# A change to a kernel

A Trainium2 kernel in raw Bass. Each change is traced through the code before it is run; then its result is given, and at the end why.

## The inputs

From the reference program:

~~~python
kernel_name = 'mk_decoder_postln_d1_seqx_r4_7a6ce6'
~~~

The reference program's inputs, by name, type and shape:

~~~text
x: float32 [4, 512, 256]
ctx_1024: float32 [4, 512, 256]
L0_attn_Wq: float32 [256, 256]
L0_attn_bq: float32 [256]
L0_attn_Wk: float32 [256, 256]
L0_attn_bk: float32 [256]
L0_attn_Wv: float32 [256, 256]
L0_attn_bv: float32 [256]
L0_attn_Wo: float32 [256, 256]
L0_attn_bo: float32 [256]
L0_xattn_Wq: float32 [256, 256]
L0_xattn_bq: float32 [256]
L0_xattn_Wk: float32 [256, 256]
L0_xattn_bk: float32 [256]
L0_xattn_Wv: float32 [256, 256]
L0_xattn_bv: float32 [256]
L0_xattn_Wo: float32 [256, 256]
L0_xattn_bo: float32 [256]
L0_ffn_gate_w: float32 [256, 8]
L0_ffn_gate_b: float32 [8]
L0_ffn_w1: float32 [8, 256, 1024]
L0_ffn_b1: float32 [8, 1024]
L0_ffn_w2: float32 [8, 1024, 256]
L0_ffn_b2: float32 [8, 256]
L0_ffn_ws1: float32 [256, 1024]
L0_ffn_bs1: float32 [1024]
L0_ffn_ws2: float32 [1024, 256]
L0_ffn_bs2: float32 [256]
~~~

## The kernel

This version passes the check below. Parts that the changes do not touch are left out, as marked.

~~~python
from contextlib import ExitStack
import concourse.bass as bass
from concourse import mybir
F = mybir.dt.float32
FR = mybir.dt.float32r
I32 = mybir.dt.int32
# ... lines 7 to 12 stand in the diff
NT = S // P
KD = D // P
E, HID = 8, 1024
NH = HID // P
HEADS, DH = 16, 16
HALF = HEADS // 2
PT_BANK = (0, 1, 4, 5)
QK_BANK = (6, 4, 7, 5)
UNITS = 16
SCALE1 = 1.0 / 16.0
# ... lines 23 to 26 left out
LOOPS = (TILES - 4) // 2
REST = 2 + 2 * LOOPS
SLOTS = TILES * P
CT = 2 * P
CHUNKS = T // CT
EARLY = 4
WARM = 24
WARM_B = 16
WARM_G = 5
WARM_E = 20
# ... lines 37 to 44 stand in the diff
          w1_d, b1T_d, w2_d, b2_d, ws1_d, bs1T_d, ws2_d, bs2_d, out_d):
    ctx = ExitStack()
    with ctx:
        def sb(name, shape, dt=F, stack=ctx):
            return stack.enter_context(nc.sbuf_tensor(name, shape, dt))
        def sem(name):
# ... lines 51 to 57 stand in the diff
        zero = sb("zero", [P, 1, 1])
        causal = sb("causal", [P, P])
        brow = sb("brow", [P, 3, D])
        bcol = sb("bcol", [P, 5, KD])
        logits = sb("logits", [P, B * NT, E])
        half_pow = sb("half_pow", [P, NT])
        stats = sb("stats", [P, NT, 6])
        mv = sb("mv", [P, 2, NT, 2])
        rstd = sb("rstd", [P, 2, NT])
        var_eps = sb("var_eps", [P, 2, NT])
# ... lines 68 to 70 left out
        pad_end = sb("pad_end", [P, TILES, 2])
        att = ExitStack()
        W_s = [sb("w1_s", [P, 4, 2, KD, D], FR, att)]
        q_stack = sb("q_stack", [P, HEADS, S], FR, att)
        W_s.append(sb("w2_s", [P, 4, 2, KD, D], FR, att))
        k_stack = sb("k_stack", [P, HEADS // 2, S], FR, att)
        a_s = sb("a_s", [P, 2, KD, S], FR, att)
        c_s = sb("c_s", [P, 2, KD, S], FR, att)
        q_s = sb("q_s", [P, KD, 2, S], FR, att)
        k_s = sb("k_s", [P, KD, 2, S], FR, att)
# ... lines 81 to 86 stand in the diff
        c_raw = sb("c_raw", [P, KD, S], F, att)
        v_wait = c_raw[:, :, :].rearrange("p k t -> p (k t)").rearrange("p (n d) -> p n d", n=NT)
        res = sb("res", [P, 2, NT, D], F, att)
        v_aug = sb("v_aug", [P, NT, HEADS, 32], F, att)
        pT = sb("pT", [P, 2, 2, 768], F, att)
        probs = pT[:, :, :, :].rearrange("p a b c -> p (a b c)")[:, 0:NT * S].rearrange(
            "p (n k) -> p n k", n=NT)
        pT_flat = pT[:, :, :, :].rearrange("p a b c -> p (a b c)")
        x2T = pT_flat[:, 0:KD * S].rearrange("p (k t) -> p k t", k=KD)
        lgT = pT_flat[:, KD * S:KD * S + P]
        raw2 = v_aug[:, :, :, :].rearrange("p a b c -> p (a b c)").rearrange(
            "p (w k n) -> p w k n", w=4, k=KD)
        attn = sb("attn", [P, NT, D], F, att)
        mx = sb("mx", [P, NT, HALF, 3], F, att)
        ncross = sb("ncross", [P, NT, HALF], F, att)
        dloc = sb("dloc", [P, 2, NT, HALF], F, att)
        wloc = sb("wloc", [P, NT, HALF], F, att)
        cw = sb("cw", [P, 4, NT, HALF], F, att)
        cmb = sb("cmb", [P, NT, HALF, DH], F, att)
        nmax = sb("nmax", [P, NT], F, att)
        den = sb("den", [P, 2, NT], F, att)
        turned = ExitStack()
        oT = sb("oT", [P, 2, 2, S], F, turned)
# ... lines 110 to 112 left out
        q1_s = sb("q1_s", [P, 2, KD, S], FR, att)
        att.close()
# ... lines 115 to 159 left out
        sb("kept", [P, EW], F, fin)
        yl = sb("yl", [P, B, NT, 2, D], F, fin)
        stats_f = sb("stats_f", [P, B, NT, 6], F, fin)
        mean_f = sb("mean_f", [P, B, NT, 2], F, fin)
        var_f, rstd_f, bias_f = (sb(n, [P, B, NT], F, fin) for n in ("var_f", "rstd_f", "bias_f"))
        fo = sb("fo", [P, B, NT, D], F, fin)
        fin.close()
        ps = ctx.enter_context(nc.psum_tensor("ps", [P, 8, 512], F))
        names = """x_in w1_in w2_in w1_hi w1_lo wvo_ps bvo_ps bvo bq_set b_in x_raw_in c_raw_in wsplit wsplit_hi consts consts2 masks xbo pad_set pad_out
          xa_hi xa_lo qk1_ps qk1_hi qk1_lo v1_ps v1_hi v1_lo s1_ps s1_max s1_exp p1_den
# ... lines 170 to 175 stand in the diff
          ws_hi ws1_lo ws2_lo sx_out sxT_ps sxT_out sx_hi sx_lo sh_ps sh_out sh_hi sh_lo sy_ps sy_out x_sum
          xT_ps xT_out meta_in h_ps h_out hT_ps hT_out y_ps y_sum y_out y_idx
          f_x f_x0 f_step f_var f_pow f_bias f_out o_sent
          """.split()
# ... lines 180 to 187 stand in the diff
            for n, (a, b) in enumerate(PARTS):
                m = nc.tensor.matmul(out, lhs(a), rhs(b), start=first and n == 0,
                                     stop=last and n == 2, skip_group_check=check)
            return m
        @block.sync
        def _(sp):
            for i in range(4):
                sp.dma_start(raw1[:, i, :, :], w_d[i].rearrange("(k p) n -> p k n", p=P)).then_inc(s["w1_in"], 16)
            sp.dma_start(x_raw[:, :, :], xT_d[:, 0:S].rearrange("(k p) t -> p k t", p=P)).then_inc(s["x_raw_in"], 16)
            sp.dma_start(bcol[:, :, :].rearrange("p i k -> p (i k)"), bcol_d).then_inc(s["b_in"], 16)
            sp.dma_start(brow[:, :, :], brow_d.partition_broadcast(P)).then_inc(s["b_in"], 16)
            sp.dma_start(gate_w[:, :, :], gate_w_d.rearrange("(k p) e -> p k e", p=P)).then_inc(s["b_in"], 16)
            sp.dma_start(gate_b[:, :], gate_b_d.rearrange("(p o) -> p o", o=1)).then_inc(s["b_in"], 16)
            for i in range(4):
                sp.dma_start(raw2[:, i, :, :], w_d[4 + i].rearrange("(k p) n -> p k n", p=P)).then_inc(s["w2_in"], 16)
            for b in range(B):
                sp.dma_start(X[:, NT * b:NT * b + NT, :],
                             x_d[b * S:(b + 1) * S, :].rearrange("(n p) d -> p n d", p=P)).then_inc(s["x_in"], 16)
            sp.dma_start(c_raw[:, :, :], cT_d[:, 0:S].rearrange("(k p) t -> p k t", p=P)).then_inc(s["c_raw_in"], 16)
            sp.wait_ge(s["pad_set"], 4)
# ... lines 208 to 233 stand in the diff
                             augT[:, :].bitcast(F)).then_inc(s["aug_in"], 16)
            def body(b, first, last):
                nb = (b + 1) % B
                if first:
                    sp.wait_ge(s["masks"], 1)
# ... lines 239 to 247 stand in the diff
                        .then_inc(s["x_raw_in"], 16)
                else:
                    sp.wait_ge(s["w1_ps"], 2 * B)
                    sp.dma_start(ws[:, 0:KD * HID].rearrange("p (k n) -> p k n", k=KD),
                                 ws1_d.rearrange("(k p) n -> p k n", p=P)).then_inc(s["ws_in"], 16)
                    sp.dma_start(ws[:, KD * HID:].rearrange("p (k n) -> p k n", k=NH),
                                 ws2_d.rearrange("(k p) n -> p k n", p=P)).then_inc(s["ws_in"], 16)
                aug_rows(b, 0)
# ... lines 256 to 272 stand in the diff
            body(B - 1, False, True)
            sp.wait_ge(s["lgT_out"], B)
            sp.wait_ge(s["x_kept"], 2 * B)
            sp.wait_ge(s["pad_out"], 32)
            sp.dma_start(b1T[:, 0:NH], bs1T_d).then_inc(s["eb_in"], 16)
            sp.dma_start(b1T[:, NH:], b1T_d).then_inc(s["eb_in"], 16)
            sp.dma_start(b2b[:, 0, :], bs2_d.partition_broadcast(P)).then_inc(s["eb_in"], 16)
            sp.dma_start(b2b[:, 1:, :], b2_d.partition_broadcast(P)).then_inc(s["eb_in"], 16)
            def load_expert(e):
# ... lines 282 to 311 left out
            for b in range(B):
                sp.dma_start(yl[:, b, :, :, :],
                             pair_out[2 * b * S:2 * (b + 1) * S, :].rearrange("(n p k) d -> p n k d", p=P, k=2))\
                    .then_inc(yl_in[b], 16)
            for b in range(B):
                sp.wait_ge(s["f_out"], b + 1)
                sp.dma_start(out_d[b * S:(b + 1) * S, :].rearrange("(n p) d -> p n d", p=P),
# ... lines 319 to 321 left out
        def _(pool):
            def split(dst, src, free, hi, lo, n):
                for sem_, value in free:
                    pool.wait_ge(s[sem_], value)
                nc.gpsimd.tensor_tensor(dst[:, 0, :, :], src[:, :, :], zero[:, :, :].broadcast_to([P, KD, S]), ALU.add)\
                    .then_inc(s[hi], 1)
                pool.wait_ge(s[hi], n + 1)
                nc.gpsimd.tensor_tensor(dst[:, 1, :, :], src[:, :, :], dst[:, 0, :, :].bitcast(F), ALU.subtract)\
                    .then_inc(s[lo], 1)
            nc.gpsimd.memset(zero[:, :, :], 0.0).then_inc(s["zeroed"], 1)
            pool.wait_ge(s["zeroed"], 1)
            split(a_s, x_raw, (("x_raw_in", 16),), "xa_hi", "xa_lo", 0)
            nc.gpsimd.memset(ident[:, :], 0.0).then_inc(s["consts"], 1)
            nc.gpsimd.memset(causal[:, :], 0.0).then_inc(s["consts"], 1)
            nc.gpsimd.memset(half_pow[:, :], -0.5).then_inc(s["consts"], 1)
            pool.wait_ge(s["consts"], 3)
            nc.gpsimd.affine_select(out=ident[:, :], in_=ident[:, :], compare_op=ALU.not_equal, fill=1.0,
                                    base=0, pattern=[[-1, P]], channel_multiplier=1).then_inc(s["consts"], 1)
            nc.gpsimd.affine_select(out=causal[:, :], in_=causal[:, :], compare_op=ALU.is_ge, fill=NEG,
                                    base=0, pattern=[[-1, P]], channel_multiplier=1).then_inc(s["consts"], 1)
# ... lines 342 to 347 stand in the diff
            pool.wait_ge(s["pad_set"], 3)
            nc.gpsimd.tensor_copy(pad_end[:, :, 0], pad_no[:, :]).then_inc(s["pad_set"], 1)
            pool.wait_ge(s["w2_in"], 16 * 4)
            for i in range(4):
                nc.gpsimd.tensor_copy(W_s[1][:, i, 0, :, :], raw2[:, i, :, :]).then_inc(s["wsplit_hi"], 1)
            for i in range(4):
                pool.wait_ge(s["wsplit_hi"], i + 1)
                nc.gpsimd.tensor_tensor(W_s[1][:, i, 1, :, :], raw2[:, i, :, :],
                                        W_s[1][:, i, 0, :, :].bitcast(F), ALU.subtract).then_inc(s["wsplit"], 1)
# ... lines 357 to 363 left out
            nc.gpsimd.memset(q_stack[:, :, :].bitcast(F), 0.0).then_inc(s["masks"], 1)
            nc.gpsimd.memset(mx[:, :, :, :], -NEG).then_inc(s["masks"], 1)
            pool.wait_ge(s["wsplit"], 4)
            nc.gpsimd.memset(v_aug[:, :, :, :], 0.0).then_inc(s["masks"], 1)
            pool.wait_ge(s["masks"], 3)
            nc.gpsimd.memset(v_aug[:, :, :, DH:DH + 1], 1.0).then_inc(s["masks"], 1)
# ... lines 370 to 376 left out
            def norm_x2(g, c):
                pool.wait_ge(s["ln_pow"], c + 1)
                rows = res[:, 1, :, :]
                nc.gpsimd.tensor_tensor(rows, rows, mv[:, 1, :, 0:1].broadcast_to([P, NT, D]), ALU.subtract)\
                    .then_inc(s["x2_sub"], 1)
                pool.wait_ge(s["x2_sub"], g + 1)
                nc.gpsimd.tensor_tensor(rows, rows, rstd[:, 1, :].unsqueeze(2).broadcast_to([P, NT, D]), ALU.mult)\
# ... lines 384 to 387 left out
            def body(b, first, last):
# ... lines 389 to 393 left out
                nc.gpsimd.tensor_tensor(v_aug[:, :, :, 0:DH], v_wait.rearrange("p n (h d) -> p n h d", d=DH),
                                        brow[:, 1:2, :].rearrange("p o (h d) -> p o h d", d=DH)
                                        .broadcast_to([P, NT, HEADS, DH]), ALU.add)\
# ... lines 397 to 412 left out
            pool.wait_ge(s["masks"], 4)
# ... lines 414 to 495 left out
        def _(act):
            def copy(out, in_, name):
                nc.scalar.activation(out, in_, ACT.Copy).then_inc(s[name], 1)
            def copy_bias(out, in_, bias, name):
                nc.scalar.activation(out, in_, ACT.Identity, bias=bias).then_inc(s[name], 1)
            def aug_rows(a, free):
# ... lines 502 to 504 left out
                copy(augT[:, :], ps[0:4 * HALF, 3, :], "augT_out")
            def glue_and_attention1(g, n, a, free):
# ... lines 507 to 515 left out
                if g is not None:
                    act.wait_ge(s["cb_out"], 2 * g + 1)
# ... lines 518 to 532 left out
                def turned(i):
                    act.wait_ge(s["pt_ps"], NT * n + i + 1)
                    at = i * (i + 1) // 2
                    copy(pT_s[:, 0, at:at + i + 1, :],
# ... lines 537 to 546 left out
            def gate_rows(g, bank):
                act.wait_ge(s["g_ps"], g + 1)
                copy(x2T, ps[:, bank:bank + 2, :], "g_out")
            def gate_logits(g, bank):
                act.wait_ge(s["lg_ps"], g + 1)
                copy_bias(lgT, ps[:, bank, 0:P], gate_b[:, 0:1], "lg_out")
            def project2(b, c, g):
                def projected(j):
                    dst, blk = (k_s, q_s)[j % 2], j // 2
                    act.wait_ge(s["qk2_ps"], 4 * b + j + 1)
                    copy_bias(dst[:, blk, 0, :], ps[:, QK_BANK[j], :], bcol[:, 4 - j % 2, blk:blk + 1], "qk2_hi")
# ... lines 558 to 561 left out
                if c is not None:
                    for away in k_away + q_away:
                        act.wait_ge(away, 16 * b)
                projected(0)
                if c is not None:
                    aug_rows(c + 1, True)
                projected(1)
                if c is not None:
                    if g is not None:
                        act.wait_ge(s["cb_out"], c)
                    local_weight(c, 0)
                if g is not None:
# ... lines 574 to 579 stand in the diff
                    copy(v_wait[:, 2 * i:2 * i + 2, :], ps[:, 6 + i, :].rearrange("p (n d) -> p n d", n=2), "v2_out")
            def half(a, c):
                if c is not None:
                    for u in range(UNITS):
                        m, i = u // 2, (u // 2) % NT
                        w = 2 * P * len(side_blocks(i))
                        bank = 2 if a is None and u % 2 else 4
                        at = 2 * UNITS * c + 2 * u
                        act.wait_ge(s["b_ps"], at + 1)
                        if m >= 2:
                            act.wait_ge(s["pv_done"], 8 * c + m - 1)
                        nc.scalar.activation(pT[:, m % 2, u % 2, 0:2 * P], ps[:, bank, 256:512], ACT.Exp, scale=SCALE2)\
                            .then_inc(s["b_exp"], 1)
                        act.wait_ge(s["b_ps"], at + 2)
                        nc.scalar.activation(pT[:, m % 2, u % 2, 2 * P:2 * P + w], ps[:, bank + 1, 0:w], ACT.Exp,
                                             scale=SCALE2).then_inc(s["b_exp"], 1)
# ... lines 596 to 601 left out
            def local_weight(c, h):
                nc.scalar.activation(wloc[:, :, :], dloc[:, h, :, :], ACT.Exp, scale=-SCALE2).then_inc(s["w_exp"], 1)
            def body(b, first, last):
# ... lines 605 to 609 left out
                else:
                    gate_rows(b - 1, 0)
                    aug_rows(2 * b + 1, True)
                    act.wait_ge(s["cb_out"], 2 * b)
# ... lines 614 to 627 left out
            def x_rows(c):
                nc.scalar.activation(xs[:, :, :], X[:, bass.ds(2 * c, 2), :], ACT.Copy).then_inc(s["sx_out"], 1)
# ... lines 630 to 664 left out
            def expert_tiles(table_expert):
# ... lines 666 to 677 left out
                def weight(t, q):
# ... lines 679 to 682 left out
                    nc.scalar.activation(yw[:, q, :], ysum[:, q, :], ACT.Copy, scale=meta[:, bass.ds(t, 1), 1])\
# ... lines 684 to 702 left out
            for b in range(B):
                act.wait_ge(s["f_bias"], b + 1)
                for n in range(NT):
                    last = nc.scalar.activation(fo[:, b, n, :], fo[:, b, n, :], ACT.Identity,
                                                scale=rstd_f[:, b, n:n + 1], bias=bias_f[:, b, n:n + 1])
                last.then_inc(s["f_out"], 1)
        @block.vector
        def _(dve):
            def lo_of(out, full, hi, name):
                nc.vector.tensor_tensor(out, full, hi.bitcast(F), ALU.subtract).then_inc(s[name], 1)
            def lo_of_bias(out, full, bias, hi, name):
                nc.vector.scalar_tensor_tensor(out=out, in0=full, scalar=bias, in1=hi.bitcast(F),
# ... lines 715 to 717 left out
            qk_hi = W_s[0][:, 0:2, 0, :, :].rearrange("p w k n -> p w (k n)")
            for i, scale in enumerate((SCALE1, 1.0)):
                nc.vector.tensor_scalar(qk_hi[:, i, :], qk[:, i, :], scale, None, ALU.mult).then_inc(s["w1_hi"], 1)
            for i, scale in enumerate((SCALE1, 1.0)):
                dve.wait_ge(s["w1_hi"], i + 1)
                nc.vector.scalar_tensor_tensor(out=W_s[0][:, i, 1, :, :].rearrange("p k n -> p (k n)"), in0=qk[:, i, :],
                                               scalar=scale, in1=qk_hi[:, i, :].bitcast(F),
                                               op0=ALU.mult, op1=ALU.subtract).then_inc(s["w1_lo"], 1)
            dve.wait_ge(s["b_in"], 64)
            nc.vector.tensor_scalar(bcol[:, 0, :], bcol[:, 0, :], SCALE1, None, ALU.mult).then_inc(s["bq_set"], 1)
            dve.wait_ge(s["wvo_ps"], 1)
            vo_hi = W_s[0][:, 2, 0, :, :].rearrange("p k n -> p (k n)")
            nc.vector.tensor_copy(vo_hi, ps[:, 0, :]).then_inc(s["w1_hi"], 1)
            dve.wait_ge(s["w1_hi"], 3)
            lo_of(W_s[0][:, 2, 1, :, :].rearrange("p k n -> p (k n)"), ps[:, 0, :], vo_hi, "w1_lo")
# ... lines 733 to 738 stand in the diff
                    last.then_inc(s["ln_step"], 1)
            def norm_var(c, slot):
                at = 3 * c
                dve.wait_ge(s["ln_step"], at + 1)
                nc.vector.memset(var_eps[:, slot, :], 0.0)
                for n in range(NT):
                    last = nc.vector.bn_aggr(mv[:, slot, n, :], stats[:, n, :])
                last.then_inc(s["ln_step"], 1)
                dve.wait_ge(s["ln_step"], at + 2)
                nc.vector.tensor_scalar(var_eps[:, slot, :], mv[:, slot, :, 1], EPS, None, ALU.add).then_inc(s["ln_step"], 1)
            def norm_x1(n, c):
                if n == 0:
                    dve.wait_ge(s["ln_pow"], c + 1)
                last = nc.vector.tensor_scalar(res[:, 0, n, :], res[:, 0, n, :], mv[:, 0, n, 0:1], rstd[:, 0, n:n + 1],
                                               ALU.subtract, ALU.mult)
# ... lines 754 to 775 left out
            def residual1(b):
                dve.wait_ge(s["p1_den"], b + 1)
                for i in range(NT):
                    if i % 2 == 0:
                        dve.wait_ge(s["w1_ps"], 2 * b + i // 2 + 1)
                    last = nc.vector.scalar_tensor_tensor(
                        out=res[:, 0, i, :], in0=ps[:, i // 2, (i % 2) * D:(i % 2 + 1) * D], scalar=den[:, 1, i:i + 1],
                        in1=X[:, bass.ds(NT * b + i, 1), :].rearrange("p o d -> p (o d)"), op0=ALU.mult, op1=ALU.add)
                last.then_inc(s["ln_res"], 1)
            def glue_and_attention1(g, n, kept):
# ... lines 786 to 810 left out
                def turned(i):
                    dve.wait_ge(s["pt_hi"], NT * n + i + 1)
                    at = i * (i + 1) // 2
                    lo_of(pT_s[:, 1, at:at + i + 1, :],
                          ps[:, PT_BANK[i], 0:(i + 1) * P].rearrange("p (j q) -> p j q", q=P),
                          pT_s[:, 0, at:at + i + 1, :], "pt_lo")
# ... lines 817 to 836 left out
            def gates(b, bank):
                dve.wait_ge(s["lgT_ps"], b + 1)
                nc.vector.tensor_copy(logits[:, bass.ts(b, NT), :],
                                      ps[:, bank, P:2 * P].rearrange("p (n e) -> p n e", e=32)[:, :, 0:E]).then_inc(s["lgT_out"], 1)
            def project2(b, g, c):
                def projected(j):
                    t, blk = (k_s, q_s)[j % 2], j // 2
                    dve.wait_ge(s["qk2_hi"], 4 * b + j + 1)
                    lo_of_bias(t[:, blk, 1, :], ps[:, QK_BANK[j], :], bcol[:, 4 - j % 2, blk:blk + 1], t[:, blk, 0, :],
                               "qk2_lo")
                dve.wait_ge(s["x1_hi"], b + 1)
                lo_of(a_s[:, 1, :, :], ps[:, 4:6, :], a_s[:, 0, :, :], "x1_lo")
                projected(0)
                projected(1)
                if c is not None:
                    if g is None:
                        dve.wait_ge(s["pad_out"], 32)
                    combine(c, 0)
                if g is not None:
# ... lines 856 to 861 stand in the diff
            def half(a, c, h, ln=None):
                if a is not None:
                    for u in range(UNITS):
                        p, n = u // NT, u % NT
                        k0, nb = max(n - 1, 0), 3 if 0 < n < NT - 1 else 2
                        r0 = k0 - n + 1
                        dve.wait_ge(s["a_ps"], UNITS * a + u + 1)
                        nc.vector.tensor_reduce(mx[:, n, 2 * p:2 * p + 2, r0:r0 + nb],
                                                ps[:, 2 * (u % 2):2 * (u % 2) + 2, 0:nb * P].rearrange("p h (b k) -> p h b k", k=P),
# ... lines 871 to 875 left out
                    at = 3 * a
# ... lines 877 to 879 left out
                    dve.wait_ge(s["a_red"], UNITS * a + UNITS)
                    nc.vector.tensor_reduce(ncross[:, :, :], mx[:, :, :, :], AX, ALU.min).then_inc(s["aug_step"], 1)
                    dve.wait_ge(s["aug_step"], at + 1)
                    nc.vector.tensor_tensor(dloc[:, h, :, :], mx[:, :, :, 1], ncross[:, :, :], ALU.subtract)
                    nc.vector.tensor_copy(by_pair(aug[:, :, 0, :]), ncross4).then_inc(s["aug_step"], 1)
                    dve.wait_ge(s["aug_step"], at + 2)
                    nc.vector.tensor_tensor(by_pair(aug[:, :, 1, :]), ncross4, by_pair(aug[:, :, 0, :]).bitcast(F), ALU.subtract)
                    nc.vector.tensor_copy(by_pair(aug[:, :, 2, :]), dloc4).then_inc(s["aug_step"], 1)
                    dve.wait_ge(s["aug_step"], at + 3)
# ... lines 889 to 894 left out
            def combine(c, h):
                def part(k, lo, hi):
                    x = ps[:, 0:NT, :].rearrange("p n (c g j d) -> p n c (g j) d", c=2, g=2, j=4)
                    return x[:, :, k, :, lo:hi]
                l_loc = part(0, DH, DH + 1).rearrange("p n j o -> p n (j o)")
                l_side = part(1, DH, DH + 1).rearrange("p n j o -> p n (j o)")
                at = 6 * c
                k = [0]
                def link(ins):
                    k[0] += 1
                    ins.then_inc(s["cb_step"], 1)
                    dve.wait_ge(s["cb_step"], at + k[0])
# ... lines 907 to 909 left out
                link(nc.vector.tensor_tensor(cw[:, 0, :, :], wloc[:, :, :], l_loc, ALU.mult))
                link(nc.vector.tensor_tensor(cw[:, 1, :, :], cw[:, 0, :, :], l_side, ALU.add))
                link(nc.vector.reciprocal(cw[:, 2, :, :], cw[:, 1, :, :]))
                link(nc.vector.tensor_tensor(cw[:, 0, :, :], wloc[:, :, :], cw[:, 2, :, :], ALU.mult))
                nc.vector.tensor_tensor(cmb[:, :, :, :], part(1, 0, DH),
                                        cw[:, 2, :, :].unsqueeze(3).broadcast_to([P, NT, HALF, DH]), ALU.mult)
                link(nc.vector.tensor_tensor(cw[:, 1, :, :], cw[:, 0, :, :], cw[:, 3, :, :], ALU.add))
                av = attn[:, :, h * P:(h + 1) * P].rearrange("p n (j d) -> p n j d", d=DH)
                link(nc.vector.tensor_tensor(av, part(0, 0, DH),
                                             cw[:, 1, :, :].unsqueeze(3).broadcast_to([P, NT, HALF, DH]), ALU.mult))
                nc.vector.tensor_tensor(av, av, cmb[:, :, :, :], ALU.add).then_inc(s["cb_out"], 1)
# ... lines 921 to 938 left out
            dve.wait_ge(s["masks"], 2)
# ... lines 940 to 986 left out
            for src, m, i, oh in ((logits, "m1", "i1", "oh1"), (R["lg2"], "m2", "i2", "oh2")):
                link(nc.vector.tensor_reduce(r1[m][:, :], src[:, :, :], AX, ALU.max))
                link(tt(R["t0"][:, :, :], src[:, :, :], bc(r1[m]), ALU.is_equal))
                link(tt(R["t0"][:, :, :], R["t0"][:, :, :], desc, ALU.mult))
                link(nc.vector.tensor_reduce(r1[i][:, :], R["t0"][:, :, :], AX, ALU.max))
                link(tt(R[oh][:, :, :], desc, bc(r1[i]), ALU.is_equal))
                if m == "m1":
                    link(nc.vector.scalar_tensor_tensor(out=R["lg2"][:, :, :], in0=R["oh1"][:, :, :], scalar=NEG,
                                                        in1=logits[:, :, :], op0=ALU.mult, op1=ALU.add))
# ... lines 996 to 1009 left out
            link(nc.vector.tensor_tensor_scan(end_e[:, :], one_e[:, :], nt_e[:, :], 0.0, ALU.mult, ALU.add))
            link(tt(beg_e[:, :], end_e[:, :], nt_e[:, :], ALU.subtract))
            link(nc.vector.tensor_scalar(beg_e[:, :], beg_e[:, :], float(P), None, ALU.mult))
# ... lines 1013 to 1015 left out
            for oh, sl in (("oh1", "s1"), ("oh2", "s2")):
                link(tt(R["t0"][:, :, :], R[oh][:, :, :], R["pos"][:, :, :], ALU.mult))
# ... lines 1018 to 1025 left out
            link(tt(r1["g2"][:, :], r1["e2"][:, :], r1["g1"][:, :], ALU.mult))
            for k, (g, sl) in enumerate((("g1", "s1"), ("g2", "s2"))):
# ... lines 1028 to 1092 left out
            def bias(b):
                dve.wait_ge(s["f_pow"], b + 1)
                nc.vector.scalar_tensor_tensor(out=bias_f[:, b, :], in0=mean_f[:, b, :, 0], scalar=-1.0,
                                               in1=rstd_f[:, b, :], op0=ALU.mult, op1=ALU.mult).then_inc(s["f_bias"], 1)
# ... lines 1097 to 1102 left out
        def _(pe):
            def keep_clock(n, w=None, bank=5):
                w = W_s[1][:, 0, 0, :, :].rearrange("p k n -> p (k n)") if w is None else w
                for _ in range(n):
                    nc.tensor.matmul(ps[:, bank, :], w[:, 0:P], w, start=True, stop=True)
            def turn(bank, src, name):
                for n in range(NT):
                    for k in range(KD):
                        m = nc.tensor.transpose(ps[:, bank + k, n * P:(n + 1) * P], src(n)[:, k * P:(k + 1) * P], ident[:, :])
# ... lines 1112 to 1114 left out
            def rows_of(bank, src, w, i, name, half=None):
                for n in range(NT) if half is None else range(2 * half, 2 * half + 2):
                    for k in range(KD):
                        m = mm3(pe, ps[:, bank + n // 2, (n % 2) * D:(n % 2 + 1) * D],
                                lambda l: src[:, l, k, n * P:(n + 1) * P], lambda l: w[:, i, l, k, :],
# ... lines 1120 to 1122 left out
            def aug_rows(a):
                pe.wait_ge(s["aug_ready"], a + 1)
                for n in range(NT):
                    m = nc.tensor.transpose(ps[0:4 * HALF, 3, n * P:(n + 1) * P],
                                            aug[:, n, :, :].rearrange("p r h -> p (r h)").bitcast(F), ident[:, :])
                m.then_inc(s["augT_ps"], 1)
            def glue_and_attention1(g, n, a, c, done):
                w = W_s[0]
# ... lines 1131 to 1154 left out
                if c is not None:
                    turn_out(c, a)
                    if n is None:
                        keep_clock(WARM)
# ... lines 1159 to 1164 left out
                if g is not None:
                    pe.wait_ge(s["cb_out"], 2 * g + 2)
# ... lines 1167 to 1171 left out
                if g is not None:
                    turn(2, lambda r: attn[:, r, :], "at_ps")
                    if n is None:
                        keep_clock(WARM // 2)
                if n is not None:
                    pe.wait_ge(s["qk1_lo"], 4 * n + 4)
                    if isinstance(n, int) and n == 0:
                        pe.wait_ge(s["consts"], 7)
# ... lines 1180 to 1186 left out
                if g is not None:
                    pe.wait_ge(s["at_lo"], g + 1)
                    rows_of(2, a_s, W_s[1], 3, "w2_ps")
                    if n is None:
                        keep_clock(WARM)
                if n is not None:
                    pe.wait_ge(s["v1_lo"], 2 * n + 2)
                    for i in range(NT):
                        pe.wait_ge(s["s1_exp"], NT * n + i + 1)
                        for j in range(i + 1):
                            m = nc.tensor.transpose(ps[:, PT_BANK[i], j * P:(j + 1) * P], probs[:, i, j * P:(j + 1) * P],
                                                    ident[:, :])
# ... lines 1199 to 1206 left out
                    if g is None:
                        keep_clock(WARM, w[:, 0, 0, :, :].rearrange("p k n -> p (k n)"))
                if g is not None and n is not None:
                    keep_clock(WARM_G)
                pe.wait_ge(s["ln_res"], done)
            def gate_logits(g, bank):
                pe.wait_ge(s["g_out"], g + 1)
                for k in range(KD):
                    for n in range(NT):
                        m = nc.tensor.matmul(ps[32 * n:32 * n + E, bank, 0:P], gate_w[:, k, :], x2T[:, k, n * P:(n + 1) * P],
                                             start=k == 0, stop=k == KD - 1, skip_group_check=True)
                m.then_inc(s["lg_ps"], 1)
            def gates(g, bank):
                pe.wait_ge(s["lg_out"], g + 1)
                nc.tensor.transpose(ps[:, bank, P:2 * P], lgT, ident[:, :]).then_inc(s["lgT_ps"], 1)
            def project2(b, c, g):
                w = W_s[1]
                def projected(j):
                    src, blk = (c_s, a_s)[j % 2], j // 2
                    for k in range(KD):
                        m = mm3(pe, ps[:, QK_BANK[j], :], lambda l: w[:, 1 - j % 2, l, k, blk * P:(blk + 1) * P],
                                lambda l: src[:, l, k, :], k == 0, k == KD - 1)
# ... lines 1229 to 1233 left out
                if g is not None:
                    pe.wait_ge(s["a_red"], UNITS * (c + 2))
# ... lines 1236 to 1243 left out
                pe.wait_ge(s["x1_lo"], b + 1)
                projected(1)
                if c is not None:
                    if g is not None:
                        pe.wait_ge(s["g_out"], g + 1)
                    turn_out(c, c + 1)
                if g is not None:
                    pe.wait_ge(s["qk2_lo"], 4 * b + 2)
                    gate_logits(g, 4)
                projected(2)
# ... lines 1254 to 1265 stand in the diff
                def pv_local(m):
                    g, i = m // NT, m % NT
                    pe.wait_ge(s["b_exp"], 2 * (UNITS * c + 2 * m + 2) - 1)
                    if i == 0 and (full or g):
                        pe.wait_ge(s["oc_out"], 2 * c + g)
                    for j in range(4):
                        nc.tensor.matmul(ps[32 * j:32 * j + 32, 6, i * P:(i + 1) * P],
                                         v_aug[:, i, hc * HALF + 4 * g + j, :],
                                         pT[:, m % 2, j // 2, (j % 2) * P:(j % 2 + 1) * P],
                                         start=True, stop=True, skip_group_check=True)
                def pv_sides(m):
                    g, i = m // NT, m % NT
                    sides = side_blocks(i)
                    pe.wait_ge(s["b_exp"], 2 * (UNITS * c + 2 * m + 2))
# ... lines 1280 to 1282 left out
                    for j in range(4):
                        out = ps[32 * j:32 * j + 32, 7, :].rearrange("p (n q) -> p n q", q=P)[:, sides[0]:sides[-1] + 1:2, :]
                        last = nc.tensor.matmul(
                            out, v_aug[:, i, hc * HALF + 4 * g + j, :],
                            pT[:, m % 2, j // 2, 2 * P + (j % 2) * w:2 * P + (j % 2 + 1) * w].rearrange("p (n q) -> p n q", q=P),
                            start=i == 0, stop=True, skip_group_check=True)
                    last.then_inc(s["pv_done"], 1)
                if c is not None:
                    pe.wait_ge(s["k_ones"], 1)
                    pe.wait_ge(s["aug_in"], 16 * (c + 1))
                for u in range(UNITS):
                    if a is not None:
# ... lines 1295 to 1303 stand in the diff
                            m = nc.tensor.matmul(ps[:, 2 * (u % 2) + j, 0:nb * P],
                                                 q_stack[0:96, ha * HALF + PAIRS * j + p, n * P:(n + 1) * P],
                                                 k_stack[0:96, ha * (HALF // 2) + p, k0 * P:(k0 + nb) * P],
                                                 start=True, stop=True)
                        m.then_inc(s["a_ps"], 1)
                    if c is not None:
                        g, i, p = u // 8, (u // 2) % NT, hc * (HALF // 2) + 2 * (u // 8) + u % 2
                        bank = 2 if a is None and u % 2 else 4
                        old = u - 1 if a is not None else u - 2
                        waits = old >= 0 or (a is not None and full)
                        if waits:
                            pe.wait_ge(s["b_exp"], 2 * (UNITS * c + old) + 1)
                        sides = side_blocks(i)
                        at = hc * HALF + p % PAIRS
                        qv = q_stack[:, at:at + PAIRS + 1:PAIRS, :]
                        nc.tensor.matmul(ps[:, bank, 256:512].rearrange("p (h q) -> p h q", h=2),
                                         k_stack[0:100, p, i * P:(i + 1) * P], qv[0:100, :, i * P:(i + 1) * P],
                                         start=True, stop=True).then_inc(s["b_ps"], 1)
                        if waits:
                            pe.wait_ge(s["b_exp"], 2 * (UNITS * c + old) + 2)
                        w = 2 * len(sides) * P
                        nc.tensor.matmul(ps[:, bank + 1, 0:w].rearrange("p (h n q) -> p h n q", h=2, q=P),
# ... lines 1326 to 1332 left out
                if c is not None:
                    pv_local(UNITS // 2 - 1)
                    pv_sides(UNITS // 2 - 1)
            def turn_out(c, a):
                pe.wait_ge(s["oc_out"], 2 * c + 2)
                pe.wait_ge(s["os_out"], 2 * c + 2)
                for n in range(NT):
                    if n == NT - 1 and a is not None:
                        pe.wait_ge(s["augT_out"], a + 1)
                    for k in range(2):
                        for g in range(2):
                            m = nc.tensor.transpose(ps[:, n, (2 * k + g) * P:(2 * k + g + 1) * P],
                                                    oT[:, g, k, n * P:(n + 1) * P], ident[:, :])
                m.then_inc(s["cb_ps"], 1)
            def body(b, first, last):
# ... lines 1348 to 1356 left out
                else:
                    pe.wait_ge(s["a_red"], UNITS * (2 * b + 2))
# ... lines 1359 to 1364 left out
                    keep_clock(WARM_B)
                    gates(b - 1, 4)
                    pe.wait_ge(s["lgT_out"], b)
                pe.wait_ge(s["cb_out"], 2 * b + 1)
# ... lines 1369 to 1380 left out
            def turn_chunk(c, first=False):
# ... lines 1382 to 1384 left out
                for k in range(KD):
                    for n in range(2):
                        m = nc.tensor.transpose(ps[:, 7, k * CT + n * P:k * CT + (n + 1) * P],
                                                xs[:, n, k * P:(k + 1) * P], ident[:, :])
                m.then_inc(s["sxT_ps"], 1)
            def shared_hidden(c, first=False):
                pe.wait_ge(s["sx_lo"], c + 1)
                for j in range(NH // 2):
                    if not first:
                        pe.wait_ge(s["sh_out"], 4 * c + j - 3)
                    for i in range(2):
                        for k in range(KD):
                            at = k * HID + (2 * j + i) * P
                            m = mm3(pe, ps[:, j, i * CT:(i + 1) * CT], lambda l: ws_s[:, l, at:at + P],
                                    lambda l: xT_s[:, l, k, :], k == 0, k == KD - 1)
                    m.then_inc(s["sh_ps"], 1)
            def shared_output(c, first=False):
                if not first:
                    pe.wait_ge(s["sy_out"], c)
                for h in range(NH):
                    if h % (NH // 2) == 0:
                        pe.wait_ge(s["sh_lo"], 2 * c + h // (NH // 2) + 1)
                    at = KD * HID + h * D
                    for n in range(2):
                        m = mm3(pe, ps[:, 4 + n, 0:D], lambda l: h_s[:, l, h, n * P:(n + 1) * P],
                                lambda l: ws_s[:, l, at:at + D], h == 0, h == NH - 1)
# ... lines 1411 to 1430 left out
            keep_clock(WARM_E, ws_s[:, 0, 0:512], 6)
# ... lines 1432 to 1435 left out
            def expert_tiles(w):
                def turn_x(t, q):
# ... lines 1438 to 1440 left out
                    for k in range(KD):
                        m = nc.tensor.transpose(ps[:, 7 * q, k * P:(k + 1) * P],
                                                xs[:, q, k * P:(k + 1) * P], ident[:, :])
# ... lines 1444 to 1459 left out
                def turn_h(t):
# ... lines 1461 to 1463 left out
                    for c in range(NH):
                        m = nc.tensor.transpose(ps[:, 4 + c // 4, (c % 4) * P:(c % 4 + 1) * P],
                                                hp[:, c * P:(c + 1) * P], ident[:, :])
# ... lines 1467 to 1519 left out
def kernel(**inputs):
# ... lines 1521 to 1527 left out
    order = np.arange(D).reshape(2, PAIRS, 2, DH).transpose(0, 2, 3, 1).reshape(D)
# ... lines 1529 to 1544 left out
    t = {n: nc.dram_tensor(f"in_{n}", arrays[f"in_{n}"].shape, F, kind="ExternalInput").ap() for n in lay}
    out = nc.dram_tensor("out", (T, D), F, kind="ExternalOutput").ap()
# ... lines 1547 to 1549 left out
    return r.results[0]["out"].reshape(B, S, D)
~~~

## The check

Each version is built for the chip and then run in the instruction-level simulator with its race detector on. The run must end, and the outputs must be finite and agree with the reference within bounds. A version can fail by a data race, a semaphore race, a deadlock, NaN or inf, wrong values, a read of memory that it has not written, or a refusal by the build. The simulator fills memory that was never written with NaN and refuses most reads of bytes that still belong to an earlier tile.

## Change 1, to the kernel above

~~~diff
--- before.py
+++ after.py
@@ -7,6 +7,7 @@
 ACT = mybir.ActivationFunctionType
 ALU = mybir.AluOpType
 AX = mybir.AxisListType.X
+AXY = mybir.AxisListType.XY
 P = 128
 B, S, D = 4, 512, 256
 T = B * S
@@ -37,8 +38,9 @@
 ROW = D + 2
 PARTS = ((0, 0), (0, 1), (1, 0))
 PAIRS = HALF // 2
-STACK_DMAS = 3 + 2 * 3
+KEY_DMAS = 3
 LATE_DMAS = 2 * 3
+STACK = 96
 def side_blocks(i):
     return [n for n in (i - 1, i + 1) if 0 <= n < NT]
 def build(nc, x_d, xT_d, cT_d, w_d, brow_d, bcol_d, gate_w_d, gate_b_d,
@@ -51,7 +53,7 @@
             return ctx.enter_context(nc.semaphore(name))
         slot_rows = nc.dram_tensor("slot_rows", (SLOTS, ROW), F, kind="Internal").ap()
         k_rows = nc.dram_tensor("k_rows", (2, 2, P, S), F, kind="Internal").ap()
-        q_rows = nc.dram_tensor("q_rows", (2, 2, P, S), F, kind="Internal").ap()
+        q_rows = nc.dram_tensor("q_rows", (2, P, S), F, kind="Internal").ap()
         pair_out = nc.dram_tensor("pair_out", (2 * T + SLOTS, D), F, kind="Internal").ap()
         X = sb("X", [P, B * NT, D])
         ident = sb("ident", [P, P])
@@ -81,6 +83,8 @@
         v_s = sb("v_s", [P, 2, NT, D], FR, att)
         pT_s = sb("pT_s", [P, 2, NT * (NT + 1) // 2, P], FR, att)
         mask_s = sb("mask_s", [P, 2, P], FR, att)
+        sel = W_s[0][:, 3, :, :, :].rearrange("p l k n -> p (l k n)")[:, 0:PAIRS * 160].rearrange("p (g c) -> p g c", g=PAIRS)
+        parity = sb("parity", [P, 2], F, att)
         aug = sb("aug", [P, NT, 4, HALF], FR, att)
         augT = sb("augT", [4 * HALF, S], FR, att)
         x_raw = sb("x_raw", [P, KD, S], F, att)
@@ -170,6 +174,7 @@
           pt_ps pt_hi pt_lo w1_ps ln_res ln_step ln_pow x1_out x2_sub x2_out x_kept zeroed k_ones
           x1_ps x1_hi x1_lo ctx_hi ctx_lo qk2_ps qk2_hi qk2_lo aug_in v_set
           a_ps a_red aug_step aug_ready augT_ps augT_out b_ps b_exp pv_done oc_out os_out
+          sel_set parity_set sel_ps sel_act sel_dve
           cb_ps w_exp cb_step cb_out v2_ps v2_out at_ps at_hi at_lo w2_ps
           g_ps g_out lg_ps lg_out lgT_ps lgT_out
           ws_in we_in eb_in r_step r_exp r_exp_in r_ps table_ready slots_ready
@@ -180,8 +185,10 @@
         s = {n: sem("s_" + n) for n in names}
         xs_in, yw_sent, st_step, st_sent = ([sem(f"s_{n}{q}") for q in range(2)]
                                             for n in ("xs_in", "yw_sent", "st_step", "st_sent"))
-        k_away, q_away = ([sem(f"s_{n}_away{h}_{part}") for h in range(2) for part in ("hi", "lo")] for n in "kq")
-        stacked, stacked_late = ([sem(f"s_{n}{h}") for h in range(2)] for n in ("stacked", "stacked_late"))
+        k_away = [sem(f"s_k_away{h}_{part}") for h in range(2) for part in ("hi", "lo")]
+        q_away = [sem(f"s_q_away_{part}") for part in ("hi", "lo")]
+        stacked = [sem(f"s_stacked{h}") for h in range(2)]
+        stacked_late = sem("s_stacked_late")
         yl_in = [sem(f"s_yl_in{b}") for b in range(B)]
         block = ctx.enter_context(nc.Block())
         def mm3(pe, out, lhs, rhs, first=True, last=True, check=False):
@@ -208,26 +215,30 @@
             sp.dma_start(slot_rows[:, 0:D].rearrange("(i p) d -> p i d", p=P),
                          attn[:, 0:1, :].broadcast_to([P, TILES, D])).then_inc(s["pad_out"], 16)
             sp.dma_start(slot_rows[:, D:].rearrange("(i p) d -> p i d", p=P), pad_end[:, :, :]).then_inc(s["pad_out"], 16)
-            def rows_away(b, h, rows, src, away, j):
+            def keys_away(b, h):
                 for part, ready in enumerate(("qk2_hi", "qk2_lo")):
-                    sp.wait_ge(s[ready], 4 * b + 2 * h + j)
-                    sp.dma_start(rows[h, part], src[:, h, part, :].bitcast(F)).then_inc(away[2 * h + part], 16)
+                    sp.wait_ge(s[ready], 4 * b + 2 * h + 1)
+                    sp.dma_start(k_rows[h, part], k_s[:, h, part, :].bitcast(F)).then_inc(k_away[2 * h + part], 16)
+            def queries_away(b):
+                for part, ready in enumerate(("qk2_hi", "qk2_lo")):
+                    sp.wait_ge(s[ready], 4 * b + 4)
+                    sp.dma_start(q_rows[part], q_s[:, 1, part, :].bitcast(F)).then_inc(q_away[part], 16)
             def stack_keys(b, h):
                 for part, secs in ((0, (0, 2)), (1, (1,))):
                     sp.wait_ge(k_away[2 * h + part], 16 * b + 16)
                     for sec in secs:
                         sp.dma_start(k_stack[32 * sec:32 * sec + 32, h * PAIRS:(h + 1) * PAIRS, :].bitcast(F),
                                      k_rows[h, part].rearrange("(r g) t -> r g t", g=PAIRS)).then_inc(stacked[h], 16)
-            def stack_queries(b, h):
-                for part_done, g0 in ((stacked, 0), (stacked_late, PAIRS // 2)):
+            def stack_queries(b):
+                for part_done, g0 in ((stacked[1], 0), (stacked_late, PAIRS // 2)):
                     for part, secs in ((0, (0, 1)), (1, (2,))):
-                        sp.wait_ge(q_away[2 * h + part], 16 * b + 16)
+                        sp.wait_ge(q_away[part], 16 * b + 16)
                         for sec in secs:
                             for par in range(2):
-                                r, at = 32 * sec + 16 * par, h * HALF + PAIRS * par + g0
+                                r, at = 32 * sec + 16 * par, HALF + PAIRS * par + g0
                                 sp.dma_start(q_stack[r:r + 16, at:at + PAIRS // 2, :].bitcast(F),
-                                             q_rows[h, part].rearrange("(a r g) t -> a r g t", a=2, g=PAIRS)
-                                             [par][:, g0:g0 + PAIRS // 2, :]).then_inc(part_done[h], 16)
+                                             q_rows[part].rearrange("(a r g) t -> a r g t", a=2, g=PAIRS)
+                                             [par][:, g0:g0 + PAIRS // 2, :]).then_inc(part_done, 16)
             def aug_rows(b, h):
                 sp.wait_ge(s["augT_out"], 2 * b + h + 1)
                 sp.dma_start(q_stack[96:100, h * HALF:(h + 1) * HALF, :].bitcast(F),
@@ -239,9 +250,8 @@
                 else:
                     sp.wait_ge(s["b_ps"], 2 * UNITS * (2 * b - 1))
                 stack_keys(b, 0)
-                stack_queries(b, 0)
-                rows_away(b, 1, k_rows, k_s, k_away, 1)
-                rows_away(b, 1, q_rows, q_s, q_away, 2)
+                keys_away(b, 1)
+                queries_away(b)
                 if not last:
                     sp.wait_ge(s["xa_lo"], b + 1)
                     sp.dma_start(x_raw[:, :, :], xT_d[:, bass.ts(nb, S)].rearrange("(k p) t -> p k t", p=P))\
@@ -256,17 +266,14 @@
                 if not first:
                     sp.wait_ge(s["b_ps"], 2 * UNITS * (2 * b))
                 stack_keys(b, 1)
-                stack_queries(b, 1)
+                stack_queries(b)
                 if not last:
                     sp.wait_ge(s["v_set"], b + 1)
                     sp.dma_start(c_raw[:, :, :], cT_d[:, bass.ts(nb, S)].rearrange("(k p) t -> p k t", p=P))\
                         .then_inc(s["c_raw_in"], 16)
-                    rows_away(b + 1, 0, k_rows, k_s, k_away, 1)
+                    keys_away(b + 1, 0)
                 aug_rows(b, 1)
-                if not last:
-                    rows_away(b + 1, 0, q_rows, q_s, q_away, 2)
-            rows_away(0, 0, k_rows, k_s, k_away, 1)
-            rows_away(0, 0, q_rows, q_s, q_away, 2)
+            keys_away(0, 0)
             body(0, True, False)
             with sp.Fori(1, B - 1) as b:
                 body(b, False, False)
@@ -342,6 +349,11 @@
             pool.wait_ge(s["consts"], 5)
             nc.gpsimd.tensor_copy(mask_s[:, 0, :], ident[:, :]).then_inc(s["consts"], 1)
             nc.gpsimd.tensor_copy(mask_s[:, 1, :], causal[:, :]).then_inc(s["consts"], 1)
+            nc.gpsimd.memset(sel.bitcast(F), 0.0).then_inc(s["sel_set"], 1)
+            pool.wait_ge(s["sel_set"], 1)
+            for at in (0, 32, 128):
+                nc.gpsimd.tensor_copy(sel[:, :, at:at + 32], ident[:, :].rearrange("p (c g) -> p g c", g=PAIRS))\
+                    .then_inc(s["sel_set"], 1)
             nc.gpsimd.memset(attn[:, 0, :], 0.0).then_inc(s["pad_set"], 1)
             nc.gpsimd.memset(pad_end[:, :, :], 0.0).then_inc(s["pad_set"], 1)
             nc.gpsimd.iota(pad_no[:, :], pattern=[[P, TILES]], base=2 * T, channel_multiplier=1).then_inc(s["pad_set"], 1)
@@ -574,6 +586,12 @@
                     gate_logits(g, 4)
                 projected(2)
                 projected(3)
+                if c is None:
+                    act.wait_ge(s["parity_set"], 1)
+                for p in range(PAIRS):
+                    act.wait_ge(s["sel_ps"], PAIRS * b + p + 1)
+                    nc.scalar.activation(q_stack[0:STACK, p, :], ps[0:STACK, p, :], ACT.Copy, scale=parity[0:STACK, 0:1])\
+                        .then_inc(s["sel_act"], 1)
                 act.wait_ge(s["ctx_lo"], b + 1)
                 for i in range(2):
                     act.wait_ge(s["v2_ps"], 2 * b + i + 1)
@@ -733,6 +751,9 @@
             dve.wait_ge(s["bvo_ps"], 1)
             nc.vector.tensor_tensor(brow[:, 0, :], ps[:, 1, 0:D], brow[:, 0, :], ALU.add).then_inc(s["bvo"], 1)
             nc.vector.memset(k_stack[96:P, :, :].bitcast(F), 1.0).then_inc(s["k_ones"], 1)
+            dve.wait_ge(s["consts"], 5)
+            nc.vector.tensor_reduce(parity[:, :], ident[:, :].rearrange("p (k a r) -> p a k r", a=2, r=DH), AXY, ALU.max)\
+                .then_inc(s["parity_set"], 1)
             def norm_stat(n, slot, c=None):
                 last = nc.vector.bn_stats(stats[:, n, :], res[:, slot, n, :])
                 if c is not None:
@@ -856,6 +877,13 @@
                     gates(g, 4)
                 projected(2)
                 projected(3)
+                if c is None:
+                    dve.wait_ge(s["parity_set"], 1)
+                    dve.wait_ge(s["masks"], 1)
+                for p in range(PAIRS):
+                    dve.wait_ge(s["sel_ps"], PAIRS * b + p + 1)
+                    nc.vector.tensor_scalar(q_stack[0:STACK, PAIRS + p, :], ps[0:STACK, p, :], parity[0:STACK, 1:2], None,
+                                            ALU.mult).then_inc(s["sel_dve"], 1)
             def out_cross(c, g):
                 dve.wait_ge(s["pv_done"], 8 * c + 4 * g + 4)
                 nc.vector.tensor_copy(oT[:, g, 1, :], ps[:, 7, :]).then_inc(s["os_out"], 1)
@@ -1254,12 +1282,23 @@
                 if g is not None:
                     gates(g, 4)
                 projected(3)
+                if c is None:
+                    pe.wait_ge(s["sel_set"], 4)
+                    pe.wait_ge(s["masks"], 1)
+                else:
+                    pe.wait_ge(s["cb_out"], c + 1)
+                pe.wait_ge(s["qk2_lo"], 4 * b + 2)
+                for p in range(PAIRS):
+                    for l in range(2):
+                        m = nc.tensor.matmul(ps[0:STACK, p, :], sel[:, p, 64 * l:64 * l + STACK], q_s[:, 0, l, :],
+                                             start=l == 0, stop=l == 1)
+                    m.then_inc(s["sel_ps"], 1)
                 for i in range(2):
                     pe.wait_ge(s["qk2_lo"], 4 * b + 1 + 2 * i)
                     rows_of(6, c_s, w, 2, "v2_ps", i)
+                pe.wait_ge(s["qk2_lo"], 4 * b + 4)
                 if c is None:
-                    keep_clock(WARM, bank=0)
-                pe.wait_ge(s["qk2_lo"], 4 * b + 4)
+                    keep_clock(WARM, bank=5)
                 if g is not None:
                     pe.wait_ge(s["lgT_out"], g + 1)
             def half(b, a, c, ha, hc, full, v2=None):
@@ -1295,9 +1334,12 @@
                         p, n = u // NT, u % NT
                         k0, nb = max(n - 1, 0), 3 if 0 < n < NT - 1 else 2
                         if u == 0:
-                            pe.wait_ge(stacked[ha], 16 * STACK_DMAS * (b + 1))
-                        if u == UNITS // 2:
-                            pe.wait_ge(stacked_late[ha], 16 * LATE_DMAS * (b + 1))
+                            pe.wait_ge(stacked[ha], 16 * (KEY_DMAS + (LATE_DMAS if ha else 0)) * (b + 1))
+                        if ha and u == UNITS // 2:
+                            pe.wait_ge(stacked_late, 16 * LATE_DMAS * (b + 1))
+                        if not ha and n == 0:
+                            pe.wait_ge(s["sel_act"], PAIRS * b + p + 1)
+                            pe.wait_ge(s["sel_dve"], PAIRS * b + p + 1)
                         if u >= 2:
                             pe.wait_ge(s["a_red"], UNITS * a + u - 1)
                         for j in range(2):
~~~

### Trace

1. The hunks, in order.
- The AXY constant is added.
- STACK_DMAS becomes KEY_DMAS = 3, LATE_DMAS stays 6, and STACK = 96 is new.
- `q_rows` loses its half index.
- `sel` is a view of `W_s[0][:, 3]`, and `parity` is a [P, 2] SBUF tensor.
- Five semaphores are added: sel_set, parity_set, sel_ps, sel_act, sel_dve. The away and stacked semaphores shrink.
- SP: half 0 of the queries no longer goes through DRAM; only half 1 does.
- Pool fills `sel`.
- ACT writes `q_stack[0:96, p]`, and DVE computes `parity` and writes `q_stack[0:96, 4+p]`. Both read PSUM bank p.
- PE project2 gains eight matmuls into banks 0 to 3, and keep_clock moves from bank 0 to bank 5.
- PE half changes its waits before the score matmuls.

2. Is `sel` the right permutation? `ident[...].rearrange("p (c g) -> p g c", g=4)` gives a one where partition = 4c+g. For l = 0, columns 0:96 hold two copies and then zeros, so the hi part goes to rows 0-31 and 32-63. For l = 1, columns 64:160 hold 64 zeros and then a copy, so lo goes to rows 64-95. The old path put hi in sections 0 and 1 and lo in section 2, with row 16*par + r taken from partition 64*par + 4r + g. These agree. Extents also fit: 4*160 = 640 of the 1024 elements at index 3.

3. Who else uses `W_s[0][:, 3]`? The printed DVE writers use indices 0:2 and 2. Other users, if any, lie in left-out lines. PE waits sel_set >= 4, which needs the memset and all three copies, before the first read.

4. Is `parity` right? "p (k a r) -> p a k r" with a=2, r=16, reduced over k and r, gives parity[p, a] = 1 when (p // 16) % 2 == a. Slot p keeps par 0 and slot 4+p keeps par 1, as the old `at = ... PAIRS * par + g0` did. DVE waits consts >= 5, which covers the affine_select on ident. ACT waits parity_set, and DVE waits it before its own read.

5. `q_stack` zeroing: DVE waits masks >= 1. ACT does not, but its `act.wait_ge(s["sel_ps"], ...)` follows PE's own masks wait, which orders it after the memset. Rows 96:100 are outside 0:96, so the aug DMA stays disjoint. Readers of half 0 from the previous batch are PE matmuls. Could they still be reading? The Trainium skill's TensorE page says matmuls start and complete in program order, so sel_ps of the new batch follows them.

6. DMA counts. Half 0: three key DMAs per batch, so 48*(b+1) on stacked[0]. Half 1: stacked[1] gets 3 keys plus, for g0 = 0, (2+1)*2 = 6 queries, so 9, which is KEY_DMAS + LATE_DMAS. stacked_late gets 6. The wait `16 * (KEY_DMAS + (LATE_DMAS if ha else 0)) * (b + 1)` matches. `queries_away` waits 4b+4, the old 4b + 2*1 + 2. ACT's wait on all away semaphores at 16*b still matches one increment of 16 per batch.

7. Banks 0 to 3 before the sel matmuls. With c set, `combine(c, 0)` reads banks 0:4 and ends with cb_out; PE waits cb_out >= c+1, which closes that read. With c None, the last printed earlier reader is residual1 on banks 0 and 1, and the glue ends with PE waiting ln_res.

8. keep_clock on bank 5: QK_BANK[3] = 5 is read by ACT and then by DVE for lo. The wait qk2_lo >= 4b+4 now stands before keep_clock, and the lo operation itself waited for the hi one. This holds.

9. What orders the sel readers against the next writers of banks 0 to 3? ACT and DVE each do, for p = 0..3: wait sel_ps >= 4b+p+1, read `ps[0:STACK, p, :]`, then increment sel_act or sel_dve. The next PE writer is half with ha = 0: `ps[:, 2 * (u % 2) + j, 0:nb * P]`, j = 0, 1. Thus u = 0 writes banks 0 and 1, and u = 1 writes banks 2 and 3.

10. The waits at those units. At u = 0, p = 0 and n = 0, so PE waits sel_act >= 4b+1 and sel_dve >= 4b+1. That says only that bank 0 has been read. At u = 1, n = 1, so neither sel wait runs. `if u >= 2` keeps the a_red wait away from both. The wait for 4b+2 comes at u = 4. These waits guard the q_stack slots (p and 4+p) and do not cover the PSUM banks.

11. Could another wait close it?
- `qk2_lo >= 4b+4` is raised by DVE in projected(3), before its four sel operations.
- `lgT_out` comes from gates, earlier still.
- stacked[0] counts key DMAs, which depend on qk2 of j = 0 and, in later trips, on earlier b_ps.
- The aug_in wait concerns head group c, from an earlier augT_out.
- v2_out, if a left-out line waits on it, follows ACT's sel reads only; DVE does not increment it.

No printed wait brings DVE's reads of banks 1, 2 and 3 before u = 0 and u = 1.

12. By hand for b = 0: sel_ps reaches 4. DVE finishes qk2_lo = 4 and begins its slot p = 0. keep_clock's 24 matmuls delay PE but create no ordering. When sel_dve = 1 and sel_act = 1, PE may write bank 1 while DVE reads bank 1 for p = 1, then banks 2 and 3 while p = 2 and 3 are pending. For b = 1, project2 has c set and no keep_clock: PE leaves qk2_lo >= 8, waits sel_dve >= 5, and then may write bank 1 just as DVE starts p = 1. The last batch has the same pattern.

13. Is this only the same bank, or the same bytes? u = 0 has nb = 2, so it writes columns 0:256 of all 128 partitions; DVE and ACT read columns 0:512 of partitions 0:96. The bytes overlap. The PSUM page also makes a TensorE write against a VectorE read of one bank and quadrant an error. From u = 2 on, a_red implies that DVE passed its sel reads, so only the first two units are exposed on the DVE side.

14. Concurrent ACT and DVE reads of bank p: both wait on the same sel_ps value and read the same bank and quadrants with no order between them. The PSUM page says that reads against reads also collide there. This is a second bank conflict on the same tensors.

15. Weighing: index algebra, DMA counts and initialisation close. The unordered PE write of banks 1 to 3 against the DVE and ACT sel reads does not close, and arises in each batch; the paired reads in step 14 add a bank conflict. The forecast is a data race in PSUM, met first in batch 0 around project2 and the first two units of half. These conflicts aside, the rest looks right.

Verdict before the run: it fails with a data race (chance of passing: 9 in 100).

### Result

The version failed with a data race.

~~~text
PsumBankConflict: PSUM bank conflict (core 0): DVE READ(ps) and the earlier Activation READ(ps) both use PSUM bank 0, partitions 0-31, and nothing orders them: the earlier instruction is Activation instruction #20 and engine DVE is only synchronized with Activation instructions through #19.
Prior Instruction I-764 : ACT Activation wait:S[s_sel_ps]>=1 out=[dt.float32r@q_stack_set:[[8192, 96], [1, 512]]] in=[dt.float32@ps_set:[[4096, 96], [1, 512]], 0, dt.float32@parity_set:[[2, 96], [1, 1]], 0] func=ActivationFunctionType.Copy  update:S[s_sel_act]++1
Current Instruction I-2417 : DVE TensorScalarPtr wait:S[s_sel_ps]>=1 out=[dt.float32r@q_stack_set+2048:[[8192, 96], [1, 512]]] in=[dt.float32@ps_set:[[4096, 96], [1, 512]], dt.float32@parity_set+1:[[2, 96], [1, 1]]] op0=AluOpType.mult reverse0=False op1=AluOpType.bypass reverse1=False apply_transpose=False is_tensor_scalar_addr=False is_scalar_tensor_tensor=False is_tensor_tensor_scan=False negate_second_output=False  update:S[s_sel_dve]++1
~~~

## Trying a fix

Step 14 found this fault: DVE I-2417 and Activation I-764 both wait only for `sel_ps` >= 1 and read bank 0, partitions 0-31. The repair chains each DVE read behind `sel_act`; steps 9 to 11's exposed PE writes receive full waits at the end of `project2`.

~~~diff
--- before.py
+++ after.py
@@ -882,5 +882,5 @@
                     dve.wait_ge(s["masks"], 1)
                 for p in range(PAIRS):
-                    dve.wait_ge(s["sel_ps"], PAIRS * b + p + 1)
+                    dve.wait_ge(s["sel_act"], PAIRS * b + p + 1)
                     nc.vector.tensor_scalar(q_stack[0:STACK, PAIRS + p, :], ps[0:STACK, p, :], parity[0:STACK, 1:2], None,
                                             ALU.mult).then_inc(s["sel_dve"], 1)
@@ -1300,4 +1300,6 @@
                 if c is None:
                     keep_clock(WARM, bank=5)
+                pe.wait_ge(s["sel_act"], PAIRS * (b + 1))
+                pe.wait_ge(s["sel_dve"], PAIRS * (b + 1))
                 if g is not None:
                     pe.wait_ge(s["lgT_out"], g + 1)
@@ -1338,7 +1340,4 @@
                         if ha and u == UNITS // 2:
                             pe.wait_ge(stacked_late, 16 * LATE_DMAS * (b + 1))
-                        if not ha and n == 0:
-                            pe.wait_ge(s["sel_act"], PAIRS * b + p + 1)
-                            pe.wait_ge(s["sel_dve"], PAIRS * b + p + 1)
                         if u >= 2:
                             pe.wait_ge(s["a_red"], UNITS * a + u - 1)
~~~

Activation waits for the matmul pair, and DVE waits for Activation's read of the same bank, so all three accesses are ordered. PE then waits for 4(b+1) on both counters before any score matmul, which covers banks 0 to 3 and the `q_stack` slots. Neither reader needs a later PE step, so no cycle appears. The remaining risk is a second fault, such as a left-out user of `W_s[0][:, 3]`. Chance of passing: 77 in 100.

The patched version failed with a data race.

~~~text
RaceCondition: Single-core race (core 0)
WRITE(ws) without proper synchronization with prior op READ(w1_s) which is PE instruction #1651, but this WRITE is only synchronized with PE instructions through #1650. The current op is SDMA packets on HWDGE queue of SP (qSPDynamicHW) engines 0,1,2,3,4,5,6,7,8,9,10,11,12,13,14,15 (#114 on engine 0).
Prior Instruction I-5502 :  PE Matmult wait:S[s_qk2_lo]>=R[PE_tmp_5002] out=[dt.float32@ps_set:[[4096, 96], [1, 512]]] in=[dt.float32r@q_s_set:[[2048, 128], [1, 512]], dt.float32r@w1_s_set+3072:[[4096, 128], [1, 96]]] start_tensor_calc=True stop_tensor_calc=False tile_size=(128, 128) tile_position=(0, 0) 
[cut]
~~~

### A second try, on top of the first

The run no longer reports the bank conflict: the first fault is gone and another now shows. SP's DMA write of `ws` is unordered against PE matmult I-5502, which reads `w1_s` at 3072. That is index 3 times 1024 elements, the start of `sel`. In its last body SP waits only for `w1_ps` >= 2 * B before it loads `ws`. That count was enough when the glue was the last PE user of `W_s[0]`. The change put `sel` there, and `project2(B - 1)` reads it later. SP is synchronized through PE #1650 and the read is #1651; the rest of the message is cut. The repair must make SP wait for the last selection matmul, `sel_ps` = PAIRS * B. Placed before both `ws` DMAs, the wait covers whatever part of the region each one writes.

~~~diff
--- before.py
+++ after.py
@@ -259,4 +259,5 @@
                 else:
                     sp.wait_ge(s["w1_ps"], 2 * B)
+                    sp.wait_ge(s["sel_ps"], PAIRS * B)
                     sp.dma_start(ws[:, 0:KD * HID].rearrange("p (k n) -> p k n", k=KD),
                                  ws1_d.rearrange("(k p) n -> p k n", p=P)).then_inc(s["ws_in"], 16)
~~~

`sel_ps` rises by PAIRS in each of the B batches, so the wait passes only after the last read of `sel`. SP has already waited for `qk2_lo` = 4B in `queries_away`, and the selection matmuls need nothing that SP issues after this point, so no deadlock is expected. What remains is a further overlap of a late buffer with `q_stack` or `parity` in left-out lines, or a value error that the races hid. Chance of passing: 82 in 100.

The patched version passed the check.

The check passes with both patches. The paired reads and the `ws` overwrite are cured; the PE waits were not tested alone, and the patched version was not run on a chip. DVE no longer reads a bank beside Activation, and the first scores wait for all eight slots. "waits only for `w1_ps`" is loose: `queries_away` waits `qk2_lo` too. "The glue was the last PE user" guesses at left-out lines.

## Why change 1 failed

The deciding rule comes from the message and the Trainium skill's PSUM page: two engines may not touch one bank and quadrant at once, reads against reads included. Before the change, half 0 of `q_stack` was filled by DMA through DRAM, so project2 had no selection reads of banks 0 to 3.

The second run showed a fault in the placement of `sel`. A load over bytes that an earlier tensor also holds must be ordered after the last reader of those bytes. The old wait on `w1_ps` counts glue matmuls; selection matmuls in the last project2 come later and raise `sel_ps`, for which SP did not wait. Before the change these lines put no such read in project2.

A chip could give wrong data too: the page measures ScalarE-read with VectorE-read raising PSUM_COLLISION and mostly giving wrong data. Both engines wait for the same increment and nothing else orders the two reads, so they can overlap; the printed lines do not fix how often.

The trace in hindsight. Step 14 decided it. Step 15 is false in rank: "the unordered PE write of banks 1 to 3 against the DVE and ACT sel reads" was put first and the paired reads were an addition, yet the message reports the paired reads. It also says that, these conflicts aside, "the rest looks right", and the second run refutes that. Step 3 came nearest to that fault: it asked who else uses `W_s[0][:, 3]`, looked at the printed writers and left the rest to left-out lines, but did not ask which later buffer takes over the bytes. The `ws` loads behind `w1_ps` were printed, their overlap with `w1_s` was not. Steps 9 to 13 describe a further fault in the printed lines, which no run reported; the patched version waits for all the selection reads at the end of project2. The v2_out remark in step 11 touches left-out lines. The counts in steps 2, 4, 6 and 12 recompute correctly.

To carry over. When a change hands one bank and quadrant of PSUM to two engines as readers, check that something orders the two reads, since reads against reads also conflict; then check that each later PE write waits for the readers of the banks it writes. When it places a new operand in an old buffer, check that whatever reuses those bytes waits for the new last reader.
